# A change to a kernel

A Trainium2 kernel in raw Bass. Each change is traced through the code before it is run; then its result is given, and at the end why.

## The inputs

From the reference program:

~~~python
kernel_name = 'mk_conv_seq_d2_conv_nchw512_d00502'
_drawn_inputs = setup_inputs
def setup_inputs(seed: int = 0):
    np.random.seed(seed)
    _w = jnp.asarray
    def _rec_inputs():
        import jax
        import jax.numpy as jnp
        _gk = jax.random.key(seed)
        x = -9.26e-05 + 0.9999 * jax.random.normal(jax.random.fold_in(_gk, 1), (8, 512, 96, 96), jnp.float32)
        return x
    x = _rec_inputs()
    def _L0_conv_setup():
        import jax, jax.numpy as jnp
        import numpy as np
        N, C, H, W = (8, 512, 96, 96)
        CQK = C // 8
        NEG = -1e+30
        key = jax.random.key(seed)
        ks = jax.random.split(key, 8)
        s = 0.02
        return {'x': jax.random.normal(ks[0], (N, C, H, W), dtype=jnp.float32), 'wq': jax.random.normal(ks[1], (CQK, C), dtype=jnp.float32) * s, 'bq': jax.random.normal(ks[2], (CQK,), dtype=jnp.float32) * s, 'wk': jax.random.normal(ks[3], (CQK, C), dtype=jnp.float32) * s, 'bk': jax.random.normal(ks[4], (CQK,), dtype=jnp.float32) * s, 'wv': jax.random.normal(ks[5], (C, C), dtype=jnp.float32) * s, 'bv': jax.random.normal(ks[6], (C,), dtype=jnp.float32) * s, 'gamma': jnp.float32(0.5)}
    _L0_conv_all = _L0_conv_setup()
    _L0_conv_in = {k: v for k, v in _L0_conv_all.items() if k in ('wq', 'bq', 'wk', 'bk', 'wv', 'bv', 'gamma', )}
    del _L0_conv_all
    def _L1_conv_setup():
        import jax, jax.numpy as jnp
        import numpy as np
        import jax.scipy.linalg as jsl
        EPS = 0.001
        GROUP_SIZE = 16
        key = jax.random.key(seed)
        x = jax.random.normal(key, (32, 512, 56, 56), dtype=jnp.float32)
        return {'x': x}
    _L1_conv_all = _L1_conv_setup()
    _L1_conv_in = {k: v for k, v in _L1_conv_all.items() if k in ()}
    del _L1_conv_all
    return {
        "x": x,
        "L0_conv_wq": _L0_conv_in["wq"],
        "L0_conv_bq": _L0_conv_in["bq"],
        "L0_conv_wk": _L0_conv_in["wk"],
        "L0_conv_bk": _L0_conv_in["bk"],
        "L0_conv_wv": _L0_conv_in["wv"],
        "L0_conv_bv": _L0_conv_in["bv"],
        "L0_conv_gamma": _L0_conv_in["gamma"],
    }
def setup_inputs(seed=0):
    import zlib
    import numpy as np
    out = dict(_drawn_inputs(seed))
    spreads = {}
    factors = {'L0_conv_bq': 8.0, 'L0_conv_bk': 8.0, 'L0_conv_bv': 8.0}
    for name, (base, spread) in spreads.items():
        noise = np.random.default_rng([zlib.crc32(name.encode()), seed]).standard_normal(out[name].shape)
        drawn = base * np.exp(spread * noise) if base else spread * noise
        out[name] = jnp.asarray(drawn.astype(out[name].dtype))
    for name, factor in factors.items():
        out[name] = (out[name] * factor).astype(out[name].dtype)
    return out
~~~

## The kernel

This version passes the check below. Parts that the changes do not touch are left out, as marked.

~~~python
from contextlib import ExitStack
import numpy as np
import concourse.bass as bass
from concourse import mybir
def criss_cross_whitening_kernel(nc, x, wq_t, bq, wk_t, bk, wv_t, bv, gamma, out):
    F32 = mybir.dt.float32
    F16 = mybir.dt.float16
    F32R = mybir.dt.float32r
    ALU = mybir.AluOpType
    ACT = mybir.ActivationFunctionType
    AX = mybir.AxisListType
    ds = bass.ds
    N, C, H, W = x.shape
    P = 128
    HW = H * W
    D = wq_t.shape[1]
    KC = C // P
    TP = 256
    NT = HW // TP
    SUB = TP // P
    TQ = 512
    NQ = HW // TQ
    QS = 6
    R = 8
    NG = H // R
    LS = 128
    RT = 4
    NTR = 2 * H // RT
    TB = 512
    NB = HW // TB
    SB = TB // P
    GS, EPS = 16, 0.001
    GROUPS = C // GS
    BPC = P // GS
    GC = 2 * P + 2
    HALF_TOP = 2.0 ** 15
    ATT_UP = 2.0 ** 14
    assert NQ % QS == 0 and NB % 3 == 0 and NG % 3 == 0
    assert H == W and NT % 6 == 0 and NB % 2 == 0 and NG % 4 == 0 and H % R == 0 and KC % 2 == 0
    PAIR_V = 2 * NG
    PAIR_A = PAIR_V + NT
    PAIR_USES = PAIR_A + KC * 2 * NG
    READY_A = 2 * NG
    PAIR_READY = READY_A + KC * 2 * NG
    BANK_G = NTR
    BANK_USES = BANK_G + KC * NB
    UNITS = SUB * NT
    D_STAT = 8
    D_FAC = 10
    D_TURN = 12
    TPT = NTR // (NT - D_TURN)
    SUMS = 2 * NG // D_STAT
    ACC_LOADS = 2 * NG // 4
    Y_PIECE = 3 * TB
    Y_STORES = 2 * HW // Y_PIECE
    BIASED = NT + KC - 2
    SMALL = 6
    CHAIN0 = 3
    BOUNDS = 9
    assert TPT == 2 and SUMS * D_STAT == 2 * NG
    x_px = x.rearrange("n (k p) h w -> n p k (h w)", p=P)
    out_px = out.rearrange("n (k p) h w -> n k p (h w)", p=P)
    v_dram = nc.dram_tensor("v_dram", [N, KC, HW, 2, P], F16)
    y_dram = nc.dram_tensor("y_dram", [N, KC, P, HW], F32)
# ... lines 65 to 67 left out
    gram_dram = nc.dram_tensor("gram_dram", [C, GC], F32)
    wmat_dram = nc.dram_tensor("wmat_dram", [GROUPS, GS, GS], F32)
    wbias_dram = nc.dram_tensor("wbias_dram", [GROUPS, GS], F32)
    ctx = ExitStack()
    with ctx:
        def sb(name, shape):
            return ctx.enter_context(nc.sbuf_tensor(name, shape, F32))
        def sem(name):
            return ctx.enter_context(nc.semaphore(name))
        qk = sb("qk", [P, 2, HW])
        att = sb("att", [P, 2, HW])
        wqk = sb("wqk", [P, KC, 2 * D])
        wv_hi = ctx.enter_context(nc.sbuf_tensor("wv_hi", [P, KC, C], F32R))
        wv_lo = ctx.enter_context(nc.sbuf_tensor("wv_lo", [P, KC, C], F32R))
        xt = sb("xt", [P, 2, KC, TP])
        xs = ctx.enter_context(nc.sbuf_tensor("xs", [P, 2, 2, KC, P], F32R))
        vbuf = ctx.enter_context(nc.sbuf_tensor("vbuf", [P, 2 * R * 2 * P], F16))
        ytr = ctx.enter_context(nc.sbuf_tensor("ytr", [P, 2, SB, GC], F16))
# ... lines 86 to 92 left out
        off_diag = sb("off_diag", [H, H])
        stat = sb("stat", [P, 10, H])
        gram_sb = sb("gram_sb", [P, KC, GC])
        cst = sb("cst", [P, 24])
        vout = vbuf[:, :].rearrange("p (u k s h c) -> p u k s h c", u=2, k=KC, s=SUB, h=2)
        xs_halves = xs[:, :, :, :, :].bitcast(F16).rearrange("p u h k c -> p u (h k c)")
        vin = [xs_halves[:, u, :].rearrange("p (r c) -> p r c", r=R) for u in range(2)]
        vin += [vbuf[:, u * R * 2 * P:(u + 1) * R * 2 * P].rearrange("p (r c) -> p r c", r=R) for u in range(2)]
        xq = att[:, :, :].rearrange("p o i -> p (o i)")[:, 0:QS * KC * TQ].rearrange("p (u k t) -> p u k t", u=QS, k=KC)
        wv_raw = qk[:, 0, 0:KC * C].rearrange("p (k c) -> p k c", k=KC)
        wv_gam = qk[:, 1, 0:KC * C].rearrange("p (k c) -> p k c", k=KC)
        wv_abs = qk[:, 0, KC * C:2 * KC * C].rearrange("p (k c) -> p k c", k=KC)
        ones_sq = qk[:, 1, KC * C:KC * C + P]
        bv_rep = qk[:, 1, KC * C + P:KC * C + P + C]
        q_lines = qk[0:D, 0, :].rearrange("p (y x) -> p y x", x=W)
        k_lines = qk[0:D, 1, :].rearrange("p (y x) -> p y x", x=W)
        q_ori = [q_lines, q_lines.rearrange("p y x -> p x y")]
        k_ori = [k_lines, k_lines.rearrange("p y x -> p x y")]
        att_lines = att[0:H, :, :].rearrange("p o (l i) -> p (o l) i", i=H)
        att_parts = att[0:H, :, :].bitcast(F16).rearrange("p o (l h i) -> p (o l) h i", h=2, i=H)
        att4 = att[0:H, :, :].rearrange("p o (l i) -> p o l i", i=H)
        acc4 = qk[:, :, :].rearrange("p u (y x) -> p u y x", x=W)
        max_r, sum_r, max_c, sum_c, joint, fac_ct, fac_r, fac_c = (stat[0:H, i, :] for i in range(8))
        factor = stat[0:H, 6:8, :].rearrange("p o l -> p (o l)")
        shifted = stat[0:H, 8:10, :]
        bias_qk, gam = cst[:, 0:1], cst[:, 1:2]
        w_norm, bv_top = cst[:, 2:3], cst[:, 3:4]
        out_bias = cst[:, 8:12]
        v_up, v_down, y_up, y_down, y_down2, x_top, v_top, y_top, x_col = (cst[:, i:i + 1] for i in range(12, 21))
        pair = ctx.enter_context(nc.psum_tensor("pair", [P, 2, 2, 512], F32))
        bank = ctx.enter_context(nc.psum_tensor("bank", [P, 2, 512], F32))
        gram_ps = ctx.enter_context(nc.psum_tensor("gram_ps", [P, 512], F32))
        stat_ps = ctx.enter_context(nc.psum_tensor("stat_ps", [P, 512], F32))
        agg_ps = [pair[:, 0, :, :], pair[:, 1, :, :], bank[:, :, :]]
        turn_ps = [bank[:, 0, :], bank[:, 1, :], stat_ps[:, :]]
        def lines(u, parts):
            return pair[0:parts, u, :, :].rearrange("p b (r i) -> p (b r) i", i=LS)[:, :, 0:H]
        def agg_lines(v):
            return agg_ps[v].rearrange("p b (r i) -> p (b r) i", i=LS)[:, :, 0:H]
        consts_loaded = sem("consts_loaded")
# ... lines 133 to 142 left out
        pair_free = sem("pair_free")
        qk_ready = sem("qk_ready")
        qk_free = sem("qk_free")
        bank_ready = sem("bank_ready")
        bank_high = sem("bank_high")
        bank_free = sem("bank_free")
        v_high = sem("v_high")
# ... lines 150 to 154 left out
        bounds_done = sem("bounds_done")
        biased = sem("biased")
# ... lines 157 to 159 left out
        exp_done = sem("exp_done")
        masked = sem("masked")
        sums_done = sem("sums_done")
        stat_t = sem("stat_t")
        shift_done = sem("shift_done")
        shift_exp = sem("shift_exp")
# ... lines 166 to 169 left out
        y_stored = [sem(f"y_stored{u}") for u in range(2)]
# ... lines 171 to 184 left out
        FT = 2304
        FN = HW // FT
        FB = 384
        HFB = FT // FB // 2
# ... lines 189 to 217 left out
                def load_x(t, u):
                    sp.dma_start(xt[:, u, :, :], x_px[n, :, :, ds(t * TP, TP)]).then_inc(x_loaded[u], 16)
# ... lines 220 to 281 left out
        def _(pool):
            pool.memset(ident[:, :], 1.0).then_inc(consts_made, 1)
            pool.memset(gram_sb[:, :, :], 0.0).then_inc(consts_made, 1)
            pool.memset(ones_sq, 1.0).then_inc(consts_made, 1)
            pool.memset(ones_row[:, :], 1.0).then_inc(consts_made, 1)
            pool.memset(off_diag[:, :], 1.0).then_inc(consts_made, 1)
            pool.wait_ge(consts_made, 5)
            pool.affine_select(out=ident[:, :], in_=ident[:, :], compare_op=ALU.is_equal, fill=0.0, base=0,
                               pattern=[[-1, P]], channel_multiplier=1).then_inc(consts_made, 1)
            pool.affine_select(out=off_diag[:, :], in_=off_diag[:, :], compare_op=ALU.not_equal, fill=0.0, base=0,
                               pattern=[[-1, H]], channel_multiplier=1).then_inc(consts_made, 1)
            pool.wait_ge(consts_made, 7)
            with pool.Fori(0, N) as n:
                def low_part(t, u, q):
                    pool.wait_ge(xs_hi, n * UNITS + t * SUB + (q + 1))
                    pool.tensor_tensor(xs[:, q, 1, :, :], xt[:, u, :, q::SUB], xs[:, q, 0, :, :].bitcast(F32),
                                       ALU.subtract).then_inc(xs_lo, 1)
                def stage(i, v):
                    pool.wait_ge(factors, n * 2 + 2)
                    pool.wait_ge(bank_ready, n * BANK_USES + i * TPT + (v + 1))
                    l = i * (TPT * RT) + v * RT
                    pool.tensor_tensor(pstage[:, v, :, :], att_lines[:, ds(l, RT), :],
                                       factor[:, ds(l, RT)].unsqueeze(2).broadcast_to([H, RT, H]),
                                       ALU.mult).then_inc(staged, 1)
                for q in range(SUB):
                    low_part(0, 0, q)
                with pool.Fori(0, NG) as g:
                    pool.wait_ge(exp_done, n * 2 * NG + g + (NG + 1))
                    cols = att4[:, 1, ds(g * R, R), :]
                    pool.tensor_tensor(cols, cols, off_diag[:, :].unsqueeze(1).broadcast_to([H, R, H]), ALU.mult).then_inc(masked, 1)
                with pool.Fori(0, D_TURN // 2) as j:
                    for u in (1, 0):
                        for q in range(SUB):
                            low_part(j * 2 + (2 - u), u, q)
                with pool.Fori(0, (NT - D_TURN) // 2 - 1) as j:
                    for u in range(2):
                        for v in range(TPT):
                            stage(j * 2 + u, v)
                        for q in range(SUB):
                            low_part(j * 2 + (D_TURN + u + 1), 1 - u, q)
                for v in range(TPT):
                    stage(NT - 2 - D_TURN, v)
                for q in range(SUB):
                    low_part(NT - 1, 1, q)
                for v in range(TPT):
                    stage(NT - 1 - D_TURN, v)
        @block.scalar
        def _(act):
            act.sem_inc(qk_free, 2)
            act.sem_inc(biased, 2)
            for u in range(2):
                act.sem_inc(v_stored[u], 16)
                act.sem_inc(y_stored[u], 16)
                act.sem_inc(out_stored[u], 16)
            act.sem_inc(fin_free[0], 2)
            act.wait_ge(weights_scaled, 1)
            nc.scalar.copy(wv_hi[:, :, :], wv_gam).then_inc(weights_hi, 1)
            nc.scalar.activation(wv_abs, wv_gam, ACT.Abs).then_inc(weights_abs, 1)
            with act.Fori(0, N) as n:
                def high_part(t, u, q, load):
                    act.wait_ge(x_loaded[u], n * (NT * 8) + load * 16)
                    act.wait_ge(unit_read, n * UNITS + t * SUB + (q + 3))
                    nc.scalar.copy(xs[:, q, 0, :, :], xt[:, u, :, q::SUB]).then_inc(xs_hi, 1)
                def split_next(t, u):
                    for q in range(SUB):
                        high_part(t + 1, 1 - u, q, load_of(t + 1, 1 - u))
                def load_of(t, u):
                    return t // 2 + 1
                def values_high(t, u, store):
                    act.wait_ge(unit_read, n * UNITS + t * SUB + (SUB + 4))
                    act.wait_ge(v_stored[u], n * (8 * NT) + store * 16 + 16)
                    nc.scalar.activation(vout[:, u, :, :, 0, :].rearrange("p k s c -> p s k c"),
                                         pair[:, u, :, :].rearrange("p s (k c) -> p s k c", c=P),
                                         ACT.Identity, scale=v_up).then_inc(v_high, 1)
                def store_v(t, u):
                    act.wait_ge(pair_free, n * PAIR_USES + t + (PAIR_V + 3))
                    act.dma_start(v_tile[n, ds(t * P, P), :, :],
                                  vout[:, u, :, :, :, :].rearrange("p k s h c -> p k (s h c)")).then_inc(v_stored[u], 16)
                def turned_high(i, v):
                    act.wait_ge(bank_ready, n * BANK_USES + i * TPT + (v + 3))
                    nc.scalar.activation(att_parts[:, ds(i * (TPT * RT) + v * RT, RT), 0, :],
                                         bank[0:H, v, 0:RT * H].rearrange("p (r i) -> p r i", i=H),
                                         ACT.Copy, scale=ATT_UP).then_inc(bank_high, 1)
                def residual(t, u):
                    for cc in range(2):
                        last = nc.scalar.activation(qk[:, cc, ds(t * TP, TP)], xt[:, u, cc, :], ACT.Identity,
                                                    bias=out_bias[:, cc:cc + 1])
                    last.then_inc(biased, 1)
                act.wait_ge(y_stored[0], n * (Y_STORES * 16) + 16)
                act.wait_ge(y_stored[1], n * (Y_STORES * 16) + 16)
                with act.Fori(0, NQ // 2) as j:
                    for u in range(2):
                        t = j * 2 + u
                        act.wait_ge(qk_ready, n * NQ + t + 1)
                        nc.scalar.activation(qk[0:D, 0, ds(t * TQ, TQ)], bank[0:D, u, :], ACT.Identity, bias=cst[0:D, 0:1])
                        nc.scalar.activation(qk[0:D, 1, ds(t * TQ, TQ)], bank[D:2 * D, u, :], ACT.Identity,
                                             bias=cst[D:2 * D, 0:1]).then_inc(qk_free, 1)
                for q in range(SUB):
                    high_part(0, 0, q, 1)
                with act.Fori(0, 2 * NG) as g:
                    act.wait_ge(pair_free, n * PAIR_USES + g + 3)
                    flat = att[0:H, :, :].rearrange("p o i -> p (o i)")[:, ds(g * R * H, R * H)]
                    nc.scalar.activation(flat, flat, ACT.Exp).then_inc(exp_done, 1)
                residual(0, 0)
                split_next(0, 0)
                values_high(0, 0, 0)
                with act.Fori(0, D_STAT // 2 - 1) as j:
                    for u in (1, 0):
                        t = j * 2 + (2 - u)
                        residual(t, u)
# ... lines 392 to 395 left out
                for t in range(D_STAT - 1, D_TURN):
                    if t == D_STAT:
                        act.wait_ge(shift_done, n * 2 + 2)
                        nc.scalar.activation(shifted, shifted, ACT.Exp).then_inc(shift_exp, 1)
                    residual(t, t % 2)
                    split_next(t, t % 2)
                    values_high(t, t % 2, t // 2)
# ... lines 403 to 462 left out
        def _(dve):
# ... lines 464 to 468 left out
            def link(ins):
                steps[0] += 1
                ins.then_inc(chain, 1)
                dve.wait_ge(chain, steps[0])
            dve.wait_ge(consts_loaded, 8 * 16)
            nc.vector.tensor_scalar(wv_gam, wv_raw, gam, None, ALU.mult).then_inc(weights_scaled, 1)
            nc.vector.memset(ytr[:, :, :, 2 * P:GC], 1.0)
            nc.vector.tensor_scalar(out_bias, out_bias, gam, None, ALU.mult)
            link(nc.vector.tensor_scalar(bv_rep, bv_rep, gam, None, ALU.mult))
            link(nc.vector.tensor_reduce(bv_top, bv_rep, AX.X, ALU.max, apply_absolute_value=True))
            dve.wait_ge(weights_hi, 1)
            nc.vector.tensor_tensor(wv_lo[:, :, :], wv_gam, wv_hi[:, :, :].bitcast(F32), ALU.subtract).then_inc(weights_lo, 1)
            dve.wait_ge(norm_ready, 1)
            link(nc.vector.tensor_reduce(w_norm, stat_ps[:, 0:C], AX.X, ALU.max))
            dve.wait_ge(consts_made, 7)
            with dve.Fori(0, N) as n:
                def values_low(t, u):
                    dve.wait_ge(v_high, n * NT + t + 1)
                    for q in range(SUB):
                        last = nc.vector.scalar_tensor_tensor(
                            vout[:, u, :, q, 1, :], pair[:, u, q, :].rearrange("p (k c) -> p k c", c=P), v_up,
                            vout[:, u, :, q, 0, :], ALU.mult, ALU.subtract)
                    last.then_inc(pair_free, 1)
                def turned_low(i, v):
                    dve.wait_ge(bank_high, n * BANK_USES + i * TPT + (v + 1))
                    l = i * (TPT * RT) + v * RT
                    nc.vector.scalar_tensor_tensor(
                        att_parts[:, ds(l, RT), 1, :], bank[0:H, v, 0:RT * H].rearrange("p (r i) -> p r i", i=H), ATT_UP,
                        att_parts[:, ds(l, RT), 0, :], ALU.mult, ALU.subtract).then_inc(bank_free, 1)
                def small(k, ins, base):
                    ins.then_inc(chain, 1)
                    dve.wait_ge(chain, n * (SMALL + BOUNDS) + (CHAIN0 + base + k))
                with dve.Fori(0, NQ // QS) as j:
                    for u in range(QS):
                        dve.wait_ge(xq_loaded[u], n * (NQ // QS * 16) + j * 16 + 16)
                        nc.vector.tensor_reduce(xmax[:, ds(j * QS + u, 1)], xq[:, u, :, :], AX.XY, ALU.max,
                                                apply_absolute_value=True).then_inc(x_seen, 1)
                dve.wait_ge(x_seen, n * NQ + NQ)
                nc.vector.tensor_reduce(x_col, xmax[:, :], AX.X, ALU.max).then_inc(bound_m, 1)
                dve.wait_ge(bound_t, n * 2 + 1)
                nc.vector.tensor_reduce(x_top[0:1, :], stat_ps[0:1, 0:P], AX.X, ALU.max).then_inc(bound_m, 1)
                dve.wait_ge(bound_t, n * 2 + 2)
                small(1, nc.vector.tensor_copy(x_top, stat_ps[:, P:P + 1]), 0)
                small(2, nc.vector.tensor_scalar(v_top, x_top, w_norm, 1e-20, ALU.mult, ALU.max), 0)
                small(3, nc.vector.tensor_scalar(y_top, x_top, v_top, bv_top, ALU.add, ALU.add), 0)
                small(4, nc.vector.reciprocal(v_up, v_top), 0)
                small(5, nc.vector.reciprocal(y_up, y_top), 0)
                small(6, nc.vector.tensor_scalar(v_up, v_up, HALF_TOP, None, ALU.mult), 0)
                small(7, nc.vector.tensor_scalar(y_up, y_up, HALF_TOP, None, ALU.mult), 0)
                small(8, nc.vector.tensor_scalar(y_down, y_top, 1.0 / HALF_TOP, None, ALU.mult), 0)
                small(9, nc.vector.tensor_scalar(v_down, v_top, 1.0 / (HALF_TOP * ATT_UP), None, ALU.mult), 0)
                nc.vector.tensor_tensor(y_down2, y_down, y_down, ALU.mult).then_inc(bounds_done, 1)
                for o in range(2):
                    mx = max_r if o == 0 else max_c
                    with dve.Fori(0, NG // 2) as g:
                        for u in range(2):
                            l = (g * 2 + u) * R
                            dve.wait_ge(pair_ready, n * PAIR_READY + g * 2 + (o * NG + u + 1))
                            nc.vector.tensor_reduce(mx[:, ds(l, R)], lines(u, H), AX.X, ALU.max).then_inc(group_max, 1)
                            dve.wait_ge(group_max, n * 2 * NG + g * 2 + (o * NG + u + 1))
                            nc.vector.tensor_tensor(att4[:, o, ds(l, R), :], lines(u, H),
                                                    mx[:, ds(l, R)].unsqueeze(2).broadcast_to([H, R, H]),
                                                    ALU.subtract).then_inc(pair_free, 1)
                for o in range(2):
                    with dve.Fori(0, D_STAT // 4) as j:
                        for u in range(2):
                            for e in range(SUMS):
                                g = j * (2 * SUMS) + (u * SUMS + e)
                                if o == 0:
                                    dve.wait_ge(exp_done, n * 2 * NG + g + 1)
                                else:
                                    dve.wait_ge(masked, n * NG + g + 1)
                                nc.vector.tensor_reduce((sum_r, sum_c)[o][:, ds(g * R, R)], att4[:, o, ds(g * R, R), :],
                                                        AX.X, ALU.add).then_inc(sums_done, 1)
                            values_low(j * 2 + (o * D_STAT // 2 + u), u)
                dve.wait_ge(stat_t, n * 2 + 1)
                max_ct, sum_ct, fac_ps = (stat_ps[0:H, i * H:(i + 1) * H] for i in range(3))
                small(1, nc.vector.tensor_tensor(joint, max_r, max_ct, ALU.max), BOUNDS)
                nc.vector.tensor_tensor(shifted[:, 0, :], max_r, joint, ALU.subtract).then_inc(shift_done, 1)
                nc.vector.tensor_tensor(shifted[:, 1, :], max_ct, joint, ALU.subtract).then_inc(shift_done, 1)
                dve.wait_ge(shift_exp, n + 1)
                nc.vector.tensor_tensor(fac_r, sum_r, shifted[:, 0, :], ALU.mult).then_inc(chain, 1)
                small(3, nc.vector.tensor_tensor(fac_ct, sum_ct, shifted[:, 1, :], ALU.mult), BOUNDS)
                small(4, nc.vector.tensor_tensor(joint, fac_r, fac_ct, ALU.add), BOUNDS)
                small(5, nc.vector.reciprocal(joint, joint), BOUNDS)
                nc.vector.tensor_tensor(fac_ct, shifted[:, 1, :], joint, ALU.mult).then_inc(chain, 1)
                nc.vector.tensor_tensor(fac_r, shifted[:, 0, :], joint, ALU.mult).then_inc(factors, 1)
                for t in range(D_STAT, D_FAC):
# ... lines 557 to 566 left out
                nc.vector.memset(ytr_slots[2][:, :, 2 * P:GC], 1.0)
                for cc in range(KC):
                    cu = cc % 2
                    ready = 2 + NT + max(cc - 1, 0)
                    for o in range(2):
                        with dve.Fori(0, NG // 3) as g:
                            if o == 0:
                                dve.wait_ge(biased, n * BIASED + ready)
                            else:
                                dve.wait_ge(pair_free, n * PAIR_USES + (PAIR_A + 2 + (2 * cc + 1) * NG))
                            for u in range(3):
                                dve.wait_ge(pair_ready, n * PAIR_READY + g * 3 + (READY_A + (2 * cc + o) * NG + u + 1))
                                l = (g * 3 + u) * R
                                dst = acc4[:, cu, ds(l, R), :] if o == 0 else acc4[:, cu, :, ds(l, R)].rearrange("p y r -> p r y")
                                nc.vector.scalar_tensor_tensor(dst, agg_lines(u), v_down, dst, ALU.mult, ALU.add).then_inc(pair_free, 1)
                    with dve.Fori(0, NB // 3) as j:
                        for u in range(3):
# ... lines 584 to 592 left out
            INV = 1.0 / (N * HW)
# ... lines 594 to 636 left out
        def _(pe):
# ... lines 638 to 643 left out
            pe.wait_ge(weights_abs, 1)
            for k in range(KC):
                last = nc.tensor.matmul(stat_ps[:, 0:C], ones_sq, wv_abs[:, k, :], start=k == 0, stop=k == KC - 1)
            last.then_inc(norm_ready, 1)
            with pe.Fori(0, N) as n:
                def project_v(t, u):
                    pe.wait_ge(pair_free, n * PAIR_USES + t + (PAIR_V + 1))
                    for q in range(SUB):
                        pe.wait_ge(xs_lo, n * UNITS + t * SUB + (q + 1))
                        terms = [(xs[:, q, a, k, :], w[:, k, :]) for k in range(KC)
                                 for a, w in ((1, wv_hi), (0, wv_lo), (0, wv_hi))]
                        for i, (lhs, rhs) in enumerate(terms):
                            last = nc.tensor.matmul(pair[:, u, q, :], lhs, rhs, start=i == 0, stop=i == len(terms) - 1)
                        last.then_inc(unit_read, 1)
                with pe.Fori(0, NQ // QS) as j:
                    for u in range(QS):
                        pe.wait_ge(xq_loaded[u], n * (NQ // QS * 16) + j * 16 + 16)
                        pe.wait_ge(bank_free, n * BANK_USES + 2)
                        pe.wait_ge(qk_free, n * NQ + j * QS + (u + 1))
                        for k in range(KC):
                            last = nc.tensor.matmul(bank[:, u % 2, :], wqk[:, k, :], xq[:, u, k, :], start=k == 0, stop=k == KC - 1)
                        last.then_inc(qk_ready, 1)
                pe.wait_ge(bound_m, n * 2 + 1)
                nc.tensor.transpose(stat_ps[0:1, 0:P], x_col, ident[:, :]).then_inc(bound_t, 1)
                pe.wait_ge(bound_m, n * 2 + 2)
                nc.tensor.matmul(stat_ps[:, P:P + 1], ones_row[:, :], x_top[0:1, :], start=True, stop=True).then_inc(bound_t, 1)
                for e in range(2 * NG):
                    o, g = divmod(e, NG)
                    if e == 0:
                        pe.wait_ge(qk_free, n * NQ + (NQ + 2))
                    pe.wait_ge(pair_free, n * PAIR_USES + (e + 1))
                    for r in range(R):
                        last = nc.tensor.matmul(lines(e % 2, H)[:, r, :], q_ori[o][:, g * R + r, :],
                                                k_ori[o][:, g * R + r, :], start=True, stop=True)
                    last.then_inc(pair_ready, 1)
                with pe.Fori(0, D_STAT // 2) as j:
                    for u in range(2):
                        project_v(j * 2 + u, u)
                pe.wait_ge(sums_done, n * 2 * NG + 2 * NG)
                nc.tensor.transpose(stat_ps[0:H, 0:H], max_c, ident[0:H, 0:H])
                nc.tensor.transpose(stat_ps[0:H, H:2 * H], sum_c, ident[0:H, 0:H]).then_inc(stat_t, 1)
                for t in range(D_STAT, D_FAC):
                    project_v(t, t % 2)
                pe.wait_ge(chain, n * (SMALL + BOUNDS) + (CHAIN0 + BOUNDS + 6))
                nc.tensor.transpose(stat_ps[0:H, 2 * H:3 * H], fac_ct, ident[0:H, 0:H]).then_inc(stat_t, 1)
                for t in range(D_FAC, D_TURN):
                    project_v(t, t % 2)
# ... lines 691 to 718 left out
                        def turn(b):
                            if b == 0:
                                pe.wait_ge(pair_free, n * PAIR_USES + cp * (4 * NG) + (PAIR_A + 2 + (cu + 1) * 2 * NG))
                            pe.wait_ge(bank_free, n * BANK_USES + cp * (2 * NB) + (BANK_G + cu * NB + max(b, 2)))
                            for s in range(SB):
                                last = nc.tensor.transpose(turn_ps[b % 3][:, s * P:(s + 1) * P],
                                                           qk[:, cu, (b * SB + s) * P:(b * SB + s + 1) * P], ident[:, :])
                            last.then_inc(bank_ready, 1)
                        def products(b):
                            if b == 0:
                                pe.wait_ge(gram_added, n * KC + cp * 2 + (cu + 1))
                            pe.wait_ge(bank_free, n * BANK_USES + cp * (2 * NB) + (BANK_G + cu * NB + b + 3))
                            for s in range(SB):
                                nc.tensor.matmul(gram_ps[:, 0:GC], ytr_slots[b % 3][:, s, 0:P], ytr_slots[b % 3][:, s, :],
                                                 start=b == 0 and s == 0, stop=False, skip_group_check=True)
                                last = nc.tensor.matmul(gram_ps[:, 2 * P:GC], ytr_slots[b % 3][:, s, P:2 * P], ytr_slots[b % 3][:, s, 2 * P:GC],
                                                        start=False, stop=b == NB - 1 and s == SB - 1, skip_group_check=True)
                            last.then_inc(ytr_free, 1)
# ... lines 737 to 754 left out
def kernel(**inputs):
# ... lines 756 to 768 left out
    args = [nc.dram_tensor(name, a.shape, mybir.dt.from_np(a.dtype), kind="ExternalInput").ap()
            for name, a in arrays.items()]
    out = nc.dram_tensor("out", arrays["x"].shape, mybir.dt.float32, kind="ExternalOutput")
# ... lines 772 to 775 left out
~~~

## The check

Each version is built for the chip and then run in the instruction-level simulator with its race detector on. The run must end, and the outputs must be finite and agree with the reference within bounds. A version can fail by a data race, a semaphore race, a deadlock, NaN or inf, wrong values, a read of memory that it has not written, or a refusal by the build. The simulator fills memory that was never written with NaN and refuses most reads of bytes that still belong to an earlier tile.

## Change 1, to the kernel above

~~~diff
--- before.py
+++ after.py
@@ -18,7 +18,7 @@
     TP = 256
     NT = HW // TP
     SUB = TP // P
-    TQ = 512
+    TQ = 384
     NQ = HW // TQ
     QS = 6
     R = 8
@@ -35,7 +35,9 @@
     GC = 2 * P + 2
     HALF_TOP = 2.0 ** 15
     ATT_UP = 2.0 ** 14
-    assert NQ % QS == 0 and NB % 3 == 0 and NG % 3 == 0
+    QP = 6
+    PX = HW // QP
+    assert NG % QP == 0 and NQ % QS == 0 and NB % 3 == 0 and NG % 3 == 0
     assert H == W and NT % 6 == 0 and NB % 2 == 0 and NG % 4 == 0 and H % R == 0 and KC % 2 == 0
     PAIR_V = 2 * NG
     PAIR_A = PAIR_V + NT
@@ -49,15 +51,16 @@
     D_FAC = 10
     D_TURN = 12
     TPT = NTR // (NT - D_TURN)
-    SUMS = 2 * NG // D_STAT
+    V_FIRST = 2
+    SUMS = 2 * NG // (D_STAT - V_FIRST)
     ACC_LOADS = 2 * NG // 4
     Y_PIECE = 3 * TB
     Y_STORES = 2 * HW // Y_PIECE
-    BIASED = NT + KC - 2
+    BIASED = NT - V_FIRST + KC - 2
     SMALL = 6
-    CHAIN0 = 3
-    BOUNDS = 9
-    assert TPT == 2 and SUMS * D_STAT == 2 * NG
+    CHAIN0 = 5
+    BOUNDS = 14
+    assert TPT == 2 and SUMS * (D_STAT - V_FIRST) == 2 * NG and NG % SUMS == 0
     x_px = x.rearrange("n (k p) h w -> n p k (h w)", p=P)
     out_px = out.rearrange("n (k p) h w -> n k p (h w)", p=P)
     v_dram = nc.dram_tensor("v_dram", [N, KC, HW, 2, P], F16)
@@ -93,21 +96,24 @@
         off_diag = sb("off_diag", [H, H])
         stat = sb("stat", [P, 10, H])
         gram_sb = sb("gram_sb", [P, KC, GC])
-        cst = sb("cst", [P, 24])
+        cst = sb("cst", [P, 26])
         vout = vbuf[:, :].rearrange("p (u k s h c) -> p u k s h c", u=2, k=KC, s=SUB, h=2)
         xs_halves = xs[:, :, :, :, :].bitcast(F16).rearrange("p u h k c -> p u (h k c)")
         vin = [xs_halves[:, u, :].rearrange("p (r c) -> p r c", r=R) for u in range(2)]
         vin += [vbuf[:, u * R * 2 * P:(u + 1) * R * 2 * P].rearrange("p (r c) -> p r c", r=R) for u in range(2)]
-        xq = att[:, :, :].rearrange("p o i -> p (o i)")[:, 0:QS * KC * TQ].rearrange("p (u k t) -> p u k t", u=QS, k=KC)
+        xq = att[:, 0, 0:QS * KC * TQ].rearrange("p (u k t) -> p u k t", u=QS, k=KC)
         wv_raw = qk[:, 0, 0:KC * C].rearrange("p (k c) -> p k c", k=KC)
         wv_gam = qk[:, 1, 0:KC * C].rearrange("p (k c) -> p k c", k=KC)
         wv_abs = qk[:, 0, KC * C:2 * KC * C].rearrange("p (k c) -> p k c", k=KC)
         ones_sq = qk[:, 1, KC * C:KC * C + P]
         bv_rep = qk[:, 1, KC * C + P:KC * C + P + C]
-        q_lines = qk[0:D, 0, :].rearrange("p (y x) -> p y x", x=W)
-        k_lines = qk[0:D, 1, :].rearrange("p (y x) -> p y x", x=W)
-        q_ori = [q_lines, q_lines.rearrange("p y x -> p x y")]
-        k_ori = [k_lines, k_lines.rearrange("p y x -> p x y")]
+        qk_raw = att[:, 1, :]
+        qk_hi, qk_swap, qk_lo = (qk[:, :, :].rearrange("p u i -> p (u i)").bitcast(F16)[:, i * HW:(i + 1) * HW] for i in range(3))
+        wqk_abs = qk[:, 1, KC * C + P + C:KC * C + P + C + KC * 2 * D].rearrange("p (k d) -> p k d", k=KC)
+        bqk_abs = qk[:, 1, KC * C + P + C + KC * 2 * D:KC * C + P + C + KC * 2 * D + 1]
+        def qk_line(part, side, o, l):
+            grid = part[side * D:(side + 1) * D, :].rearrange("p (y x) -> p y x", x=W)
+            return grid[:, l, :] if o == 0 else grid[:, :, l]
         att_lines = att[0:H, :, :].rearrange("p o (l i) -> p (o l) i", i=H)
         att_parts = att[0:H, :, :].bitcast(F16).rearrange("p o (l h i) -> p (o l) h i", h=2, i=H)
         att4 = att[0:H, :, :].rearrange("p o (l i) -> p o l i", i=H)
@@ -119,6 +125,8 @@
         w_norm, bv_top = cst[:, 2:3], cst[:, 3:4]
         out_bias = cst[:, 8:12]
         v_up, v_down, y_up, y_down, y_down2, x_top, v_top, y_top, x_col = (cst[:, i:i + 1] for i in range(12, 21))
+        qk_up, e_down, qk_top = (cst[:, i:i + 1] for i in range(21, 24))
+        wqk_norm, bqk_sum = cst[:, 24:25], cst[:, 25:26]
         pair = ctx.enter_context(nc.psum_tensor("pair", [P, 2, 2, 512], F32))
         bank = ctx.enter_context(nc.psum_tensor("bank", [P, 2, 512], F32))
         gram_ps = ctx.enter_context(nc.psum_tensor("gram_ps", [P, 512], F32))
@@ -143,6 +151,10 @@
         pair_free = sem("pair_free")
         qk_ready = sem("qk_ready")
         qk_free = sem("qk_free")
+        qk_high = sem("qk_high")
+        qk_low = sem("qk_low")
+        qk_swapped = [sem(f"qk_swapped{i}") for i in range(QP)]
+        edge_loaded = sem("edge_loaded")
         bank_ready = sem("bank_ready")
         bank_high = sem("bank_high")
         bank_free = sem("bank_free")
@@ -303,13 +315,14 @@
                     pool.tensor_tensor(pstage[:, v, :, :], att_lines[:, ds(l, RT), :],
                                        factor[:, ds(l, RT)].unsqueeze(2).broadcast_to([H, RT, H]),
                                        ALU.mult).then_inc(staged, 1)
-                for q in range(SUB):
-                    low_part(0, 0, q)
+                for t in range(V_FIRST + 1):
+                    for q in range(SUB):
+                        low_part(t, t % 2, q)
                 with pool.Fori(0, NG) as g:
                     pool.wait_ge(exp_done, n * 2 * NG + g + (NG + 1))
                     cols = att4[:, 1, ds(g * R, R), :]
                     pool.tensor_tensor(cols, cols, off_diag[:, :].unsqueeze(1).broadcast_to([H, R, H]), ALU.mult).then_inc(masked, 1)
-                with pool.Fori(0, D_TURN // 2) as j:
+                with pool.Fori(V_FIRST // 2, D_TURN // 2) as j:
                     for u in (1, 0):
                         for q in range(SUB):
                             low_part(j * 2 + (2 - u), u, q)
@@ -328,7 +341,7 @@
         @block.scalar
         def _(act):
             act.sem_inc(qk_free, 2)
-            act.sem_inc(biased, 2)
+            act.sem_inc(biased, 4)
             for u in range(2):
                 act.sem_inc(v_stored[u], 16)
                 act.sem_inc(y_stored[u], 16)
@@ -336,6 +349,8 @@
             act.sem_inc(fin_free[0], 2)
             act.wait_ge(weights_scaled, 1)
             nc.scalar.copy(wv_hi[:, :, :], wv_gam).then_inc(weights_hi, 1)
+            nc.scalar.activation(wqk_abs, wqk[:, :, :], ACT.Abs)
+            nc.scalar.activation(bqk_abs, bias_qk, ACT.Abs)
             nc.scalar.activation(wv_abs, wv_gam, ACT.Abs).then_inc(weights_abs, 1)
             with act.Fori(0, N) as n:
                 def high_part(t, u, q, load):
@@ -353,8 +368,8 @@
                     nc.scalar.activation(vout[:, u, :, :, 0, :].rearrange("p k s c -> p s k c"),
                                          pair[:, u, :, :].rearrange("p s (k c) -> p s k c", c=P),
                                          ACT.Identity, scale=v_up).then_inc(v_high, 1)
-                def store_v(t, u):
-                    act.wait_ge(pair_free, n * PAIR_USES + t + (PAIR_V + 3))
+                def store_v(t, u, place=PAIR_V):
+                    act.wait_ge(pair_free, n * PAIR_USES + t + (place + 3))
                     act.dma_start(v_tile[n, ds(t * P, P), :, :],
                                   vout[:, u, :, :, :, :].rearrange("p k s h c -> p k (s h c)")).then_inc(v_stored[u], 16)
                 def turned_high(i, v):
@@ -367,25 +382,48 @@
                         last = nc.scalar.activation(qk[:, cc, ds(t * TP, TP)], xt[:, u, cc, :], ACT.Identity,
                                                     bias=out_bias[:, cc:cc + 1])
                     last.then_inc(biased, 1)
-                act.wait_ge(y_stored[0], n * (Y_STORES * 16) + 16)
-                act.wait_ge(y_stored[1], n * (Y_STORES * 16) + 16)
                 with act.Fori(0, NQ // 2) as j:
                     for u in range(2):
                         t = j * 2 + u
                         act.wait_ge(qk_ready, n * NQ + t + 1)
-                        nc.scalar.activation(qk[0:D, 0, ds(t * TQ, TQ)], bank[0:D, u, :], ACT.Identity, bias=cst[0:D, 0:1])
-                        nc.scalar.activation(qk[0:D, 1, ds(t * TQ, TQ)], bank[D:2 * D, u, :], ACT.Identity,
-                                             bias=cst[D:2 * D, 0:1]).then_inc(qk_free, 1)
+                        nc.scalar.activation(qk_raw[:, ds(t * TQ, TQ)], bank[:, u, 0:TQ], ACT.Identity, bias=bias_qk).then_inc(qk_free, 1)
                 for q in range(SUB):
                     high_part(0, 0, q, 1)
+                def qk_parts(i):
+                    nc.scalar.activation(qk_hi[:, i * PX:(i + 1) * PX], qk_raw[:, i * PX:(i + 1) * PX],
+                                         ACT.Identity, scale=qk_up).then_inc(qk_high, 1)
+                def swap(i):
+                    act.wait_ge(qk_high, n * QP + (i + 1))
+                    for a in range(2):
+                        act.dma_start(qk_swap[a * D:(a + 1) * D, i * PX:(i + 1) * PX],
+                                      qk_hi[(1 - a) * D:(2 - a) * D, i * PX:(i + 1) * PX]).then_inc(qk_swapped[i], 16)
+                act.wait_ge(y_stored[0], n * (Y_STORES * 16) + 16)
+                act.wait_ge(y_stored[1], n * (Y_STORES * 16) + 16)
+                act.wait_ge(qk_free, n * NQ + (NQ + 2))
+                act.wait_ge(bounds_done, n + 1)
+                for t in range(V_FIRST):
+                    for i in range(t * QP // V_FIRST, (t + 1) * QP // V_FIRST):
+                        qk_parts(i)
+                        if i > 0:
+                            swap(i - 1)
+                    split_next(t, t % 2)
+                    values_high(t, t % 2, 0)
+                swap(QP - 1)
+                for t in range(V_FIRST):
+                    store_v(t, t % 2, 0)
                 with act.Fori(0, 2 * NG) as g:
-                    act.wait_ge(pair_free, n * PAIR_USES + g + 3)
+                    act.wait_ge(pair_free, n * PAIR_USES + g + (V_FIRST + 3))
                     flat = att[0:H, :, :].rearrange("p o i -> p (o i)")[:, ds(g * R * H, R * H)]
-                    nc.scalar.activation(flat, flat, ACT.Exp).then_inc(exp_done, 1)
-                residual(0, 0)
-                split_next(0, 0)
-                values_high(0, 0, 0)
-                with act.Fori(0, D_STAT // 2 - 1) as j:
+                    nc.scalar.activation(flat, flat, ACT.Exp, scale=e_down[0:H, :]).then_inc(exp_done, 1)
+                act.dma_start(qk[:, :, 0:V_FIRST * TP], x_px[n, :, 0:2, 0:V_FIRST * TP]).then_inc(edge_loaded, 16)
+                residual(V_FIRST, 0)
+                split_next(V_FIRST, 0)
+                values_high(V_FIRST, 0, 1)
+                act.wait_ge(edge_loaded, n * 16 + 16)
+                for cc in range(2):
+                    nc.scalar.activation(qk[:, cc, 0:V_FIRST * TP], qk[:, cc, 0:V_FIRST * TP], ACT.Identity,
+                                         bias=out_bias[:, cc:cc + 1])
+                with act.Fori(V_FIRST // 2, D_STAT // 2 - 1) as j:
                     for u in (1, 0):
                         t = j * 2 + (2 - u)
                         residual(t, u)
@@ -396,7 +434,7 @@
                 for t in range(D_STAT - 1, D_TURN):
                     if t == D_STAT:
                         act.wait_ge(shift_done, n * 2 + 2)
-                        nc.scalar.activation(shifted, shifted, ACT.Exp).then_inc(shift_exp, 1)
+                        nc.scalar.activation(shifted, shifted, ACT.Exp, scale=e_down[0:H, :]).then_inc(shift_exp, 1)
                     residual(t, t % 2)
                     split_next(t, t % 2)
                     values_high(t, t % 2, t // 2)
@@ -480,6 +518,8 @@
             nc.vector.tensor_tensor(wv_lo[:, :, :], wv_gam, wv_hi[:, :, :].bitcast(F32), ALU.subtract).then_inc(weights_lo, 1)
             dve.wait_ge(norm_ready, 1)
             link(nc.vector.tensor_reduce(w_norm, stat_ps[:, 0:C], AX.X, ALU.max))
+            link(nc.vector.tensor_reduce(wqk_norm, gram_ps[:, 0:2 * D], AX.X, ALU.max))
+            link(nc.vector.tensor_scalar(bqk_sum, gram_ps[:, 2 * D:2 * D + 1], 1e-20, None, ALU.max))
             dve.wait_ge(consts_made, 7)
             with dve.Fori(0, N) as n:
                 def values_low(t, u):
@@ -510,14 +550,26 @@
                 dve.wait_ge(bound_t, n * 2 + 2)
                 small(1, nc.vector.tensor_copy(x_top, stat_ps[:, P:P + 1]), 0)
                 small(2, nc.vector.tensor_scalar(v_top, x_top, w_norm, 1e-20, ALU.mult, ALU.max), 0)
-                small(3, nc.vector.tensor_scalar(y_top, x_top, v_top, bv_top, ALU.add, ALU.add), 0)
-                small(4, nc.vector.reciprocal(v_up, v_top), 0)
-                small(5, nc.vector.reciprocal(y_up, y_top), 0)
-                small(6, nc.vector.tensor_scalar(v_up, v_up, HALF_TOP, None, ALU.mult), 0)
-                small(7, nc.vector.tensor_scalar(y_up, y_up, HALF_TOP, None, ALU.mult), 0)
-                small(8, nc.vector.tensor_scalar(y_down, y_top, 1.0 / HALF_TOP, None, ALU.mult), 0)
-                small(9, nc.vector.tensor_scalar(v_down, v_top, 1.0 / (HALF_TOP * ATT_UP), None, ALU.mult), 0)
+                small(3, nc.vector.tensor_scalar(qk_top, x_top, wqk_norm, bqk_sum, ALU.mult, ALU.add), 0)
+                small(4, nc.vector.reciprocal(qk_up, qk_top), 0)
+                small(5, nc.vector.tensor_scalar(qk_up, qk_up, HALF_TOP, None, ALU.mult), 0)
+                small(6, nc.vector.tensor_scalar(e_down, qk_top, 1.0 / HALF_TOP, None, ALU.mult), 0)
+                small(7, nc.vector.tensor_tensor(e_down, e_down, e_down, ALU.mult), 0)
+                small(8, nc.vector.tensor_scalar(y_top, x_top, v_top, bv_top, ALU.add, ALU.add), 0)
+                small(9, nc.vector.reciprocal(v_up, v_top), 0)
+                small(10, nc.vector.reciprocal(y_up, y_top), 0)
+                small(11, nc.vector.tensor_scalar(v_up, v_up, HALF_TOP, None, ALU.mult), 0)
+                small(12, nc.vector.tensor_scalar(y_up, y_up, HALF_TOP, None, ALU.mult), 0)
+                small(13, nc.vector.tensor_scalar(y_down, y_top, 1.0 / HALF_TOP, None, ALU.mult), 0)
+                small(14, nc.vector.tensor_scalar(v_down, v_top, 1.0 / (HALF_TOP * ATT_UP), None, ALU.mult), 0)
                 nc.vector.tensor_tensor(y_down2, y_down, y_down, ALU.mult).then_inc(bounds_done, 1)
+                dve.wait_ge(qk_free, n * NQ + (NQ + 2))
+                for t in range(V_FIRST):
+                    for i in range(t * QP // V_FIRST, (t + 1) * QP // V_FIRST):
+                        dve.wait_ge(qk_high, n * QP + (i + 1))
+                        nc.vector.scalar_tensor_tensor(qk_lo[:, i * PX:(i + 1) * PX], qk_raw[:, i * PX:(i + 1) * PX], qk_up,
+                                                       qk_hi[:, i * PX:(i + 1) * PX], ALU.mult, ALU.subtract).then_inc(qk_low, 1)
+                    values_low(t, t % 2)
                 for o in range(2):
                     mx = max_r if o == 0 else max_c
                     with dve.Fori(0, NG // 2) as g:
@@ -529,18 +581,16 @@
                             nc.vector.tensor_tensor(att4[:, o, ds(l, R), :], lines(u, H),
                                                     mx[:, ds(l, R)].unsqueeze(2).broadcast_to([H, R, H]),
                                                     ALU.subtract).then_inc(pair_free, 1)
-                for o in range(2):
-                    with dve.Fori(0, D_STAT // 4) as j:
-                        for u in range(2):
-                            for e in range(SUMS):
-                                g = j * (2 * SUMS) + (u * SUMS + e)
-                                if o == 0:
-                                    dve.wait_ge(exp_done, n * 2 * NG + g + 1)
-                                else:
-                                    dve.wait_ge(masked, n * NG + g + 1)
-                                nc.vector.tensor_reduce((sum_r, sum_c)[o][:, ds(g * R, R)], att4[:, o, ds(g * R, R), :],
-                                                        AX.X, ALU.add).then_inc(sums_done, 1)
-                            values_low(j * 2 + (o * D_STAT // 2 + u), u)
+                for t in range(V_FIRST, D_STAT):
+                    for e in range(SUMS):
+                        o, g = divmod((t - V_FIRST) * SUMS + e, NG)
+                        if o == 0:
+                            dve.wait_ge(exp_done, n * 2 * NG + (g + 1))
+                        else:
+                            dve.wait_ge(masked, n * NG + (g + 1))
+                        nc.vector.tensor_reduce((sum_r, sum_c)[o][:, g * R:(g + 1) * R], att4[:, o, g * R:(g + 1) * R, :],
+                                                AX.X, ALU.add).then_inc(sums_done, 1)
+                    values_low(t, t % 2)
                 dve.wait_ge(stat_t, n * 2 + 1)
                 max_ct, sum_ct, fac_ps = (stat_ps[0:H, i * H:(i + 1) * H] for i in range(3))
                 small(1, nc.vector.tensor_tensor(joint, max_r, max_ct, ALU.max), BOUNDS)
@@ -567,7 +617,7 @@
                 nc.vector.memset(ytr_slots[2][:, :, 2 * P:GC], 1.0)
                 for cc in range(KC):
                     cu = cc % 2
-                    ready = 2 + NT + max(cc - 1, 0)
+                    ready = 4 + NT - V_FIRST + max(cc - 1, 0)
                     for o in range(2):
                         with dve.Fori(0, NG // 3) as g:
                             if o == 0:
@@ -644,10 +694,13 @@
             pe.wait_ge(weights_abs, 1)
             for k in range(KC):
                 last = nc.tensor.matmul(stat_ps[:, 0:C], ones_sq, wv_abs[:, k, :], start=k == 0, stop=k == KC - 1)
+            for k in range(KC):
+                nc.tensor.matmul(gram_ps[:, 0:2 * D], ones_sq, wqk_abs[:, k, :], start=k == 0, stop=k == KC - 1)
+            last = nc.tensor.matmul(gram_ps[:, 2 * D:2 * D + 1], ones_sq, bqk_abs, start=True, stop=True)
             last.then_inc(norm_ready, 1)
             with pe.Fori(0, N) as n:
-                def project_v(t, u):
-                    pe.wait_ge(pair_free, n * PAIR_USES + t + (PAIR_V + 1))
+                def project_v(t, u, place=PAIR_V):
+                    pe.wait_ge(pair_free, n * PAIR_USES + t + (place + 1))
                     for q in range(SUB):
                         pe.wait_ge(xs_lo, n * UNITS + t * SUB + (q + 1))
                         terms = [(xs[:, q, a, k, :], w[:, k, :]) for k in range(KC)
@@ -661,22 +714,29 @@
                         pe.wait_ge(bank_free, n * BANK_USES + 2)
                         pe.wait_ge(qk_free, n * NQ + j * QS + (u + 1))
                         for k in range(KC):
-                            last = nc.tensor.matmul(bank[:, u % 2, :], wqk[:, k, :], xq[:, u, k, :], start=k == 0, stop=k == KC - 1)
+                            last = nc.tensor.matmul(bank[:, u % 2, 0:TQ], wqk[:, k, :], xq[:, u, k, :], start=k == 0, stop=k == KC - 1)
                         last.then_inc(qk_ready, 1)
                 pe.wait_ge(bound_m, n * 2 + 1)
                 nc.tensor.transpose(stat_ps[0:1, 0:P], x_col, ident[:, :]).then_inc(bound_t, 1)
                 pe.wait_ge(bound_m, n * 2 + 2)
                 nc.tensor.matmul(stat_ps[:, P:P + 1], ones_row[:, :], x_top[0:1, :], start=True, stop=True).then_inc(bound_t, 1)
+                for t in range(V_FIRST):
+                    project_v(t, t % 2, 0)
                 for e in range(2 * NG):
                     o, g = divmod(e, NG)
-                    if e == 0:
-                        pe.wait_ge(qk_free, n * NQ + (NQ + 2))
-                    pe.wait_ge(pair_free, n * PAIR_USES + (e + 1))
+                    if e < NG and e % (NG // QP) == 0:
+                        pe.wait_ge(qk_low, n * QP + (e // (NG // QP) + 1))
+                        pe.wait_ge(qk_swapped[e // (NG // QP)], n * 32 + 32)
+                    pe.wait_ge(pair_free, n * PAIR_USES + (V_FIRST + e + 1))
                     for r in range(R):
-                        last = nc.tensor.matmul(lines(e % 2, H)[:, r, :], q_ori[o][:, g * R + r, :],
-                                                k_ori[o][:, g * R + r, :], start=True, stop=True)
+                        l = g * R + r
+                        terms = [(qk_line(qk_lo, 0, o, l), qk_line(qk_swap, 0, o, l)),
+                                 (qk_line(qk_swap, 1, o, l), qk_line(qk_lo, 1, o, l)),
+                                 (qk_line(qk_hi, 0, o, l), qk_line(qk_swap, 0, o, l))]
+                        for i, (q, k) in enumerate(terms):
+                            last = nc.tensor.matmul(lines(e % 2, H)[:, r, :], q, k, start=i == 0, stop=i == 2)
                     last.then_inc(pair_ready, 1)
-                with pe.Fori(0, D_STAT // 2) as j:
+                with pe.Fori(V_FIRST // 2, D_STAT // 2) as j:
                     for u in range(2):
                         project_v(j * 2 + u, u)
                 pe.wait_ge(sums_done, n * 2 * NG + 2 * NG)
~~~

### Trace

1. The hunks in diff order:
   - TQ becomes 384, so NQ=24. QP=6 and PX=1536 are new.
   - V_FIRST=2, SUMS=24/6=4, BIASED=36, CHAIN0=5, BOUNDS=14.
   - cst gets 26 columns.
   - xq shrinks to `att[:, 0, ...]`. `qk_raw` is `att[:, 1, :]`. qk is recast as F16 `qk_hi`, `qk_swap`, `qk_lo`. `wqk_abs` and `bqk_abs` are placed in qk.
   - New semaphores: qk_high, qk_low, qk_swapped[6], edge_loaded.
   - Pool does low parts 0..2 before masking.
   - Scalar presets `biased` to 4, adds the abs tables, the scaling, the swaps, two early value tiles and an edge load of x, and gives Exp a scale.
   - Vector adds two norms and five bounds, writes qk_lo, and unrolls the sums.
   - PE adds norm matmuls in gram_ps, early project_v, and scores of three F16 terms.

2. Shapes. HW=9216, NT=36, NG=12. xq needs 6·4·384 = 9216 floats, exactly one half of att, so it does not meet qk_raw in the other half. The asserts hold: 12%6, 24%6, 24=4·6, 12%4. A bank takes 384 of 512 floats. The xmax declaration and the SP loads of xq are left out.

3. Aliases in qk, in fp32 columns.
   - qk_hi is 0..4607 of half 0, qk_swap is 4608..9215 of half 0, and qk_lo is 0..4607 of half 1.
   - wqk_abs sits at 2688..3199 of half 1 and bqk_abs at 3200, just after bv_rep (2176..2687). No two prelude values overlap.
   - Does image 0 overwrite wv_abs or wqk_abs too early? Scalar waits `bounds_done`, which Vector posts after `norm_ready`, after PE's reads. Vector's qk_lo follows the same `norm_ready`. Closed.

4. Prelude. `wqk_abs` reads wqk and `bqk_abs` reads bias_qk. Scalar has waited `weights_scaled`, which follows `consts_loaded` at 128. PE's `weights_abs` comes from a later Scalar instruction, and the Trainium skill gives that queue as strict FIFO. The gram_ps groups at columns 0..127 and 128 run one after the other, so the second start clears bits of a finished group, not data. `ones_sq` sums over partitions onto all rows, so qk_top = x_top·wqk_norm + bqk_sum is a true bound.

5. Chain counts. Links are bv_rep, bv_top, w_norm, wqk_norm, bqk_sum: 5. There are fourteen bound steps, then six increments: small 1, fac_r, small 3, 4, 5, fac_ct. PE's wait for fac_ct is n·20+25, which matches. Whether the left-out tail of Vector continues the count by these names is not visible.

6. Projection. Chunk c waits qk_free n·24+c+1 with a preset of 2, so chunk 2 needs the first copy. Chunk parity equals u%2. Scalar rereads qk_raw only after `qk_free, n * NQ + (NQ + 2)`. Vector waits the same.

7. Can qk_raw damage the previous image's attention? Scalar reaches it only after its work of image n-1, which depends on PE's last turns, which follow the aggregation. qk itself is written only after both y_stored waits, which moved but were not dropped. The swap DMAs are issued by Scalar after those waits, and Vector's qk_lo follows through qk_high.

8. The early tiles.
   - PE project_v(0) waits pair_free 1, project_v(1) waits 2; the preset is 2. Score e=0 waits 3, which is values_low(0). e=23 waits 26.
   - Exp g waits g+5: preset 2, two values, then g+1 scores. store_v(0, place 0) waits 3.
   - project_v(2) waits 27 = 2+2+23, the release of score 22, the last in slot 0. PAIR_USES still counts 24+36+96.
   - Units: high_part(1) waits unit_read 5 and 6, which are tile 0's reads; high_part(2) waits 7 and 8. Pool does low parts 0, 1, 2 and then 3..12, none doubled or missing.
   - values_high(2,0,1) wants v_stored[0] at 32, which store_v(0) supplies.

9. Could they deadlock? Scalar runs qk_parts 0..2, splits tile 1 after PE's tile 0, then values_high(0). Vector does qk_lo 0..2, then values_low(0). PE needs only xs_lo and pair_free. Tile 2 must be loaded into xt slot 0 before any residual. `biased` preset at 4 stands for the two skipped residuals, and SP's own wait is left out. The ready value is 4+34=38, equal to the old 2+36, and each image adds 34+2=36. No cycle shows.

10. Swap. Partitions 64..127 go to 0..63 and back, two DMAs of 16 per piece. PE waits n·32+32, the full count of both, so no partial count can satisfy it. A piece is 16 rows, two score groups; e=0 waits piece 0, e=2 piece 1, e=10 piece 5. Column scores from e=12 follow all six pieces. qk_low implies qk_high.

11. Values. qk_up = 2^15/qk_top, so qk_hi stays within F16. The terms are q_lo·k_hi, q_hi·k_lo and q_hi·k_hi; sides 0 and 1 give just these. Scores carry qk_up², removed by `scale=e_down` with e_down=(qk_top/2^15)², in both the first Exp and `shifted`. Maxima and joint share the scaled unit. The missing lo·lo term is about 2^-22 relative.

12. The second term reads partitions 64..127, the others 0..63, all into one PSUM region. The Trainium skill's PSUM page warns that TensorE writes from different row tiles into one bank can collide on the chip, and must be kept apart by software. No semaphore stands between these three matmuls. Is this a failure? They are one accumulation chain on one engine, and the TensorE page has matmuls complete in program order. It also lets different row groups overlap. Order alone therefore does not exclude a bank conflict, and whether the detector counts one within PE's own queue is not settled by the code. This stays open.

13. Edge load. After the last Exp, whose wait implies all scores have been read, x columns 0..511 for two chunks are loaded into qk. residual(2) writes 512.. onward, disjoint. The bias pass waits `edge_loaded, n * 16 + 16`. Later `biased` increments on the same FIFO engine cover it for Vector.

14. Sums. t=2..7 with four groups each: t=2 gives o=0, g=0..3; t=4 ends o=0 at g=11; t=7 ends o=1. values_low(2) needs exps and Scalar only, and masks do not wait on Vector. sums_done reaches 24.

15. Weighing. Counts, aliases and scales close on the printed lines. The riskiest new access by ordering is PE's read of qk_swap, closed by `pe.wait_ge(qk_swapped[e // (NG // QP)], n * 32 + 32)`. What remains is the row-tile switch inside one bank, a possible conflict (B) rather than a certain one, plus the unseen SP waits. The forecast is a pass, with the row-tile conflict as the main risk.

Verdict before the run: it passes the check (chance of passing: 66 in 100).

### Result

The version failed with a data race.

~~~text
PsumBankConflict: PSUM bank conflict (core 0): PE WRITE(pair) and the earlier PE WRITE(pair) both use PSUM bank 0, partitions 0-31, and nothing orders them: the earlier instruction is PE instruction #156 and engine PE is only synchronized with PE instructions through #131. PSUM collision: two Tensor Engine matmuls from different row tiles (stationary operands at SBUF partitions 0 and 64, tiling mode 64x128) write the same PSUM bank quadrant (partitions 0-95 and 0-95) without ordering. The PE array runs different row tiles of one tiling mode concurrently; on trn2 this is NRT error 1004 (PSUM_COLLISION) at 4 or more fp32 columns per matmul and silently wrong sums at 1-2 columns.
Prior Instruction I-4601 :  PE Matmult wait:S[pair_free]>=R[PE_tmp_4598] out=[dt.float32@pair_set:[[2048, 96], [1, 96]]] in=[dt.float16@qk_set+9216:[[36864, 64], [1, 96]], dt.float16@qk_set+18432:[[36864, 64], [1, 96]]] start_tensor_calc=True stop_tensor_calc=False tile_size=(64, 128) tile_position=(0, 0) 
Current Instruction I-4602 :  PE Matmult out=[dt.float32@pair_set:[[2048, 96], [1, 96]]] in=[dt.float16@qk_set+2377728:[[36864, 64], [1, 96]], dt.float16@qk_set+2368512:[[36864, 64], [1, 96]]] start_tensor_calc=False stop_tensor_calc=False tile_size=(64, 128) tile_position=(64, 0) 
~~~

## Trying a fix

Step 12 found this fault. PE instruction #156 (I-4601) multiplies at tile position (0, 0), and I-4602 is the `qk_swap`, `qk_lo` term of side 1 at (64, 0), into `pair` bank 0. PE had synchronized only through #131. Moving `k_lo` to partitions 0 to 63 puts all three terms in one row tile.

~~~diff
--- before.py
+++ after.py
@@ -109,5 +109,5 @@
         bv_rep = qk[:, 1, KC * C + P:KC * C + P + C]
         qk_raw = att[:, 1, :]
-        qk_hi, qk_swap, qk_lo = (qk[:, :, :].rearrange("p u i -> p (u i)").bitcast(F16)[:, i * HW:(i + 1) * HW] for i in range(3))
+        qk_hi, qk_swap, qk_lo, qk_swap_lo = (qk[:, :, :].rearrange("p u i -> p (u i)").bitcast(F16)[:, i * HW:(i + 1) * HW] for i in range(4))
         wqk_abs = qk[:, 1, KC * C + P + C:KC * C + P + C + KC * 2 * D].rearrange("p (k d) -> p k d", k=KC)
         bqk_abs = qk[:, 1, KC * C + P + C + KC * 2 * D:KC * C + P + C + KC * 2 * D + 1]
@@ -395,7 +395,9 @@
                 def swap(i):
                     act.wait_ge(qk_high, n * QP + (i + 1))
-                    for a in range(2):
-                        act.dma_start(qk_swap[a * D:(a + 1) * D, i * PX:(i + 1) * PX],
-                                      qk_hi[(1 - a) * D:(2 - a) * D, i * PX:(i + 1) * PX]).then_inc(qk_swapped[i], 16)
+                    act.dma_start(qk_swap[0:D, i * PX:(i + 1) * PX],
+                                  qk_hi[D:2 * D, i * PX:(i + 1) * PX]).then_inc(qk_swapped[i], 16)
+                    act.wait_ge(qk_low, n * QP + (i + 1))
+                    act.dma_start(qk_swap_lo[0:D, i * PX:(i + 1) * PX],
+                                  qk_lo[D:2 * D, i * PX:(i + 1) * PX]).then_inc(qk_swapped[i], 16)
                 act.wait_ge(y_stored[0], n * (Y_STORES * 16) + 16)
                 act.wait_ge(y_stored[1], n * (Y_STORES * 16) + 16)
@@ -732,5 +734,5 @@
                         l = g * R + r
                         terms = [(qk_line(qk_lo, 0, o, l), qk_line(qk_swap, 0, o, l)),
-                                 (qk_line(qk_swap, 1, o, l), qk_line(qk_lo, 1, o, l)),
+                                 (qk_line(qk_hi, 0, o, l), qk_line(qk_swap_lo, 0, o, l)),
                                  (qk_line(qk_hi, 0, o, l), qk_line(qk_swap, 0, o, l))]
                         for i, (q, k) in enumerate(terms):
~~~

All score operands now start at partition 0, so no row tile changes inside a bank. The fourth F16 quarter of `qk` is free until the residuals, and two DMAs per piece keep the count at 32. Scalar's new wait on `qk_low` needs only pieces already scaled, so no cycle arises. The stopped run never reached the edge load or the left-out SP waits, where a second fault could show; a pass remains likelier. Chance of passing: 77 in 100.

The patched version passed the check.

The pass bears out that `qk_swap_lo` at partitions 0 to 63 removes the row-tile crossing; the patched version was not run on a chip. This cures the fault. The `q_hi` copy is gone, and Scalar's DMA issue now waits on `qk_low`. By the rule, semaphore waits inside the `r` loop, before and after each side 1 term, would also do; that was not run. "needs only pieces already scaled" is wrong: pieces 3 to 5 also wait behind `values_low(0)` in Vector's order. That needs `values_high(0)`, which Scalar issues before `swap(3)`, so there is still no cycle. "never reached" holds for the edge load, which follows all the scores; for the SP waits it is a guess, since those lines are left out.

## Why change 1 failed

The rule stands in the message and on the Trainium skill's PSUM page: different row tiles may not access one PSUM bank at the same time, and software must order them. Queue order does not.

The passing kernel took queries and keys from `qk[0:D, ...]`, so its scores used only one row tile.

A chip would be harmed too: the page measured error 1004 at four or more fp32 columns. This kernel on a chip: not run.

The trace in hindsight. Step 12 reached the very pair, then left it open, and step 15 forecast a pass over it. It said: "They are one accumulation chain on one engine, and the TensorE page has matmuls complete in program order." It let that weigh against the PSUM page, which measures this case as a collision. Belonging to one accumulation chain is no exemption there.

The printed code was enough: the second pair in `terms` takes side 1, its neighbours take side 0, and no `pe.wait_ge` stands inside the `r` loop.

Step 15 also called the conflict possible rather than certain; the missing order is the same for every line of every score group. Step 11 approved the three terms on values alone. The counts of steps 2, 3, 5, 8, 10 and 14 hold when redone, and the patched version passed with them unchanged.

To carry over. When a change makes matmuls that share a PSUM bank and quadrant take operands from different start partitions, such as 0 and 64 at K=64, look for a semaphore wait between them. TensorE program order, even within one accumulation group, does not order different row tiles of one tiling mode.
